# A change to a kernel

A Trainium2 kernel in Tile. Each change is traced through the code before it is run; then its result is given, and at the end why.

## The inputs

The reference program's inputs, by name, type and shape:

~~~text
L0_attn_x: float32 [8, 1024, 256]
L0_attn_Wq: float32 [256, 256]
L0_attn_bq: float32 [256]
L0_attn_Wk: float32 [256, 256]
L0_attn_bk: float32 [256]
L0_attn_Wv: float32 [256, 256]
L0_attn_bv: float32 [256]
L0_attn_Wo: float32 [256, 256]
L0_attn_bo: float32 [256]
L0_ffn_w_freq_real: float32 [256, 256]
L0_ffn_w_freq_imag: float32 [256, 256]
L0_ffn_bias: float32 [256]
L1_attn_W_kqv: float32 [256, 768]
L1_attn_m: float32 [16, 1, 1]
L1_ffn_ln1_weight: float32 [256]
L1_ffn_ln1_bias: float32 [256]
L1_ffn_ln2_weight: float32 [256]
L1_ffn_ln2_bias: float32 [256]
L1_ffn_qkv_weight: float32 [512, 256]
L1_ffn_proj_weight: float32 [256, 256]
L1_ffn_router_weight: float32 [256, 8]
L1_ffn_moe_w1: float32 [8, 256, 1024]
L1_ffn_moe_w2: float32 [8, 1024, 256]
~~~

## The kernel

This version passes the check below. Parts that the changes do not touch are left out, as marked.

~~~python
# ... lines 1 to 3 stand in the diff
from concourse import mybir
from concourse.masks import make_identity
from concourse._compat import with_exitstack
F32 = mybir.dt.float32
BF16 = mybir.dt.bfloat16
I32 = mybir.dt.int32
AF = mybir.ActivationFunctionType
ALU = mybir.AluOpType
AX = mybir.AxisListType
PSUM = bass.MemoryType.PSUM
DRAM = bass.MemoryType.DRAM
P = 128
EPS = 1e-5
# ... lines 17 to 49 left out
):
    nc = tc.nc
    N, S, D = x.shape
    H = m1.shape[1] * 4
    HD = D // H
    E, _, F = w1.shape
    NB = S // P
    NT = N * NB
    CAP = -(-(N * S * 2 * 5) // (E * 4))
    GS = 512 if CAP % 512 == 0 else P
    SH = min(S, 512)
    TG = min(NB, 4)
    NHG = H // 4
    ctx.enter_context(nc.allow_non_contiguous_dma(reason="small parameter layouts"))
    const = ctx.enter_context(tc.tile_pool(name="const", bufs=1))
    dram = ctx.enter_context(tc.tile_pool(name="dram", bufs=1, space=DRAM))
    small = ctx.enter_context(tc.tile_pool(name="small", bufs=4))
    def big(name):
        return bigs[-1].tile([P, 1024], F32, tag="big", name=name)
    quarters, bigs = [], []
    def quarter(name):
        return quarters[-1].tile([P, 512], F32, tag="s", name=name)
    xmid = dram.tile([N * S, D], F32, tag="xmid", name="xmid")
# ... lines 73 to 76 left out
    def load_col(ap, name, pool=const):
        t = pool.tile([P, 2], F32, tag=name, name=name)
        nc.gpsimd.dma_start(out=t, in_=ap.rearrange("(c p) -> p c", p=P))
        return t
    def load_row(ap, name, width, pool=const):
        t = pool.tile([P, width], F32, tag=name, name=name)
        nc.gpsimd.dma_start(out=t, in_=ap.partition_broadcast(P))
# ... lines 84 to 90 stand in the diff
    wq_s = load_w(wq0, "wq_s", D, early)
    wo_s = load_w(wo0, "wo_s", D, early)
    wqk_s = early.tile([P, 2, 2, 512], F32, tag="wqk_s", name="wqk_s")
    nc.scalar.dma_start(out=wqk_s, in_=wqk1.rearrange("(c p) t f -> p c t f", p=P))
    wv1_s = load_w(wv1, "wv1_s", D, early)
    bq_c = load_col(bq0, "bq_c", early)
    bk_c = load_col(bk0, "bk_c", early)
    bv_c = load_col(bv0, "bv_c", early)
    bo_r = load_row(bo0, "bo_r", D, early)
    fb_r = load_row(fbias, "fb_r", D, early)
    m_c = early.tile([P, NHG], F32, tag="m_c", name="m_c")
    nc.gpsimd.dma_start(out=m_c, in_=m1)
    kpos = early.tile([P, S], F32, tag="kpos", name="kpos")
    nc.sync.dma_start(out=kpos, in_=pos[0])
    qpos = early.tile([P, S], F32, tag="qpos", name="qpos")
    nc.sync.dma_start(out=qpos, in_=pos[1])
# ... lines 107 to 111 left out
    ident = const.tile([P, P], F32, tag="ident", name="ident")
    make_identity(nc, ident)
    mhalf = const.tile([P, max(N, NB)], F32, tag="mhalf", name="mhalf")
    nc.gpsimd.memset(mhalf, -0.5)
    ident_h = early.tile([P, P], BF16, tag="ident_h", name="ident_h")
    nc.vector.tensor_copy(out=ident_h, in_=ident)
    masks = []
    for name, way in (("late_keys", 1), ("early_queries", -1)):
# ... lines 120 to 132 left out
        masks.append(t)
# ... lines 134 to 138 left out
    for e in range(E):
        nc.sync.dma_start(
            out=xg[e * CAP : (e + 1) * CAP, :].rearrange("(p r) d -> p r d", p=P),
            in_=zero.unsqueeze(1).to_broadcast([P, CAP // P, D]),
        )
    state = {"flip": 0}
    def evacuate(dst, src):
        state["flip"] ^= 1
        if state["flip"]:
            nc.vector.tensor_copy(out=dst, in_=src)
        else:
            nc.scalar.copy(out=dst, in_=src)
    def evacuate_affine(dst, src, w, b):
        state["flip"] ^= 1
        if state["flip"]:
            nc.vector.tensor_scalar(
                out=dst, in0=src, scalar1=w, scalar2=b, op0=ALU.mult, op1=ALU.add
            )
        else:
            nc.scalar.activation(dst, src, AF.Identity, bias=b, scale=w)
    def transpose_blocks(dst, src, nblk, name, affine=None):
        for c in range(2):
            for j0 in range(0, nblk, 4):
                jn = min(4, nblk - j0)
                pt = quarter(f"{name}_{c}_{j0}")
                for j in range(jn):
                    nc.tensor.transpose(
                        pt[:, j * P : (j + 1) * P],
                        src[:, j0 + j, c * P : (c + 1) * P],
                        ident,
                    )
                d = dst[:, c, j0 * P : (j0 + jn) * P]
                if affine is None:
                    evacuate(d, pt[:, : jn * P])
                else:
                    w, b = affine
                    evacuate_affine(d, pt[:, : jn * P], w[:, c : c + 1], b[:, c : c + 1])
    def layernorm(outs, ins, name):
        g = len(ins)
        st = small.tile([P, g, 6], F32, tag="ln_st", name=f"{name}_st", padded_shape=[P, 8, 6])
        mv = small.tile([P, g, 2], F32, tag="ln_mv", name=f"{name}_mv", padded_shape=[P, 8, 2])
        rs = small.tile([P, g], F32, tag="ln_rs", name=f"{name}_rs", padded_shape=[P, 8])
        for i in range(g):
            nc.vector.bn_stats(out=st[:, i, :], in_=ins[i])
            nc.vector.bn_aggr(out=mv[:, i, :], in_=st[:, i, :])
        nc.gpsimd.tensor_scalar(
            out=rs, in0=mv[:, :, 1], scalar1=EPS, scalar2=None, op0=ALU.add
        )
        nc.gpsimd.tensor_tensor(out=rs, in0=rs, in1=mhalf[:, :g], op=ALU.pow)
        for i in range(g):
            nc.vector.tensor_scalar(
                out=outs[i],
                in0=ins[i],
                scalar1=mv[:, i, 0:1],
                scalar2=rs[:, i : i + 1],
                op0=ALU.subtract,
                op1=ALU.mult,
            )
    def token_matmul(ps, lhs_t, j0, jn, rhs, width=D):
        for j in range(jn):
            for c in range(2):
                nc.tensor.matmul(
                    ps[:, j * width : (j + 1) * width],
                    lhsT=lhs_t[:, c, (j0 + j) * P : (j0 + j + 1) * P],
                    rhs=rhs[:, c, :],
                    start=(c == 0),
                    stop=(c == 1),
                )
    def feature_matmul(ps, rhs_t, w, o0):
        for s0 in range(0, S, SH):
            for c in range(2):
                nc.tensor.matmul(
                    ps[:, s0 : s0 + SH],
                    lhsT=w[:, c, o0 : o0 + P],
                    rhs=rhs_t[:, c, s0 : s0 + SH],
                    start=(c == 0),
                    stop=(c == 1),
                )
    weff = early.tile([P, 2, D], F32, tag="weff", name="weff")
    with tc.tile_pool(name="dftp", bufs=1) as dp:
# ... lines 219 to 224 left out
        for t, terms in enumerate((((0, 0), (1, 1)), ((1, 0), (0, 2)))):
            for kc in range(2):
                pt = quarter(f"dft_{t}_{kc}")
# ... lines 228 to 239 left out
        for dc in range(2):
# ... lines 241 to 248 left out
                        start=(n_mm == 0),
                        stop=(n_mm == 3),
                    )
                    n_mm += 1
            nc.vector.tensor_copy(out=weff[:, dc, :], in_=pt[:, :D])
    VE = 32
    with (
# ... lines 256 to 263 stand in the diff
        tc.tile_pool(name="outs", bufs=2) as outp,
# ... lines 265 to 272 stand in the diff
            t = valp.tile([P, NB, H, VE], F32, tag=f"vv{u}", name=f"vv{u}")
            nc.gpsimd.memset(t, 0.0)
            nc.gpsimd.memset(t[:, :, :, HD : HD + 1], 1.0)
            vvs.append(t)
            t = valp.tile([P, NB, P], F32, tag=f"nm{u}", name=f"nm{u}")
            nc.gpsimd.memset(t, 0.0)
            nms.append(t)
# ... lines 280 to 443 stand in the diff
                (0, ((3, 0), (2, 0), (1, 0), (0, 0))),
                (512, ((7, 0), (7, 1), (6, 0), (5, 0), (4, 0), (6, 1), (5, 1), (4, 1))),
            )
# ... lines 447 to 453 stand in the diff
            diag = k0 + kn == (i + 1) * P
            for u in range(2):
                r0 = 32 * (2 * pair + u)
                nc.tensor.matmul(
                    ps[:, u, :kn],
                    lhsT=qt[r0 : r0 + 32, i * P : (i + 1) * P],
                    rhs=kt[r0 : r0 + 32, k0 : k0 + kn],
# ... lines 461 to 463 left out
            def rest():
# ... lines 465 to 467 left out
                    )
                nc.vector.tensor_reduce(
                    out=mxs[g % 2][:, i, 2 * pair : 2 * pair + 2, half],
                    in_=ps[:, :, :kn],
                    axis=AX.X,
                    op=ALU.max,
# ... lines 474 to 489 stand in the diff
            nc.vector.tensor_tensor(
                out=qt1[:, i0 * P : (i0 + 4) * P],
                in0=pt,
                in1=qt[:, i0 * P : (i0 + 4) * P],
# ... lines 494 to 500 stand in the diff
            diag = kb * P >= q0
            for u in range(2):
                r0 = 32 * (2 * pair + u)
                nc.tensor.matmul(
                    st[:, u, :w],
                    lhsT=kt[r0 : r0 + 32, kb * P : (kb + 1) * P],
                    rhs=qt1[r0 : r0 + 32, q0 + off : q0 + 512],
# ... lines 508 to 510 left out
            pT = ptp.tile([P, 2, 512], F32, tag="pT", name=f"pT{n}_{g}_{q0}_{kb}_{pair}")
            def rest():
# ... lines 513 to 516 left out
                nc.scalar.activation(pT[:, :, :w], st[:, :, :w], AF.Exp)
            return pT, rest
        pvs = {}
        def products(n, g, q0, kb, tiles):
            if kb == 0:
                pvs[n, g, q0] = ps_pv.tile([P, 512], F32, tag="pv", name=f"pv{n}_{g}_{q0}")
            pv, vv = pvs[n, g, q0], vvs[n % 2]
            off = max(0, kb * P - q0)
            for hh in range(4):
                nc.tensor.matmul(
                    pv[32 * hh : 32 * hh + 32, off:512],
                    lhsT=vv[:, kb, 4 * g + hh, :],
                    rhs=tiles[hh // 2][:, hh % 2, : 512 - off],
                    start=(kb == 0),
# ... lines 531 to 539 stand in the diff
                nc.tensor.transpose(
                    po[:, k * P : (k + 1) * P], o[:, k * P : (k + 1) * P], ident
                )
            po4 = po.rearrange("p (i h e) -> p i h e", h=4, e=VE)
            rs = stat.tile([P, 4, 4], F32, tag="rsum", name=f"rs{n}_{g}_{q0}")
            nc.vector.reciprocal(out=rs, in_=po4[:, :, :, HD])
            ah = outp.tile([P, 4, 4, HD], F32, tag="ah", name=f"ah{n}_{g}_{q0}")
            nc.vector.tensor_tensor(
                out=ah,
                in0=po4[:, :, :, :HD],
# ... lines 550 to 555 stand in the diff
                out=xh_, in0=xh_, in1=ah.rearrange("p i h d -> p i (h d)"), op=ALU.add
# ... lines 557 to 572 stand in the diff
                    rests = []
                    if cur:
                        tiles[pair], r = weights(*cur, q0, kb, 1 - pair)
                        rests.append(r)
                    if nxt:
# ... lines 578 to 617 stand in the diff
    wqkv_s = load_w(wqkv, "wqkv_s", 512)
    wproj_s = load_w(wproj, "wproj_s", D)
    xpool = ctx.enter_context(tc.tile_pool(name="xres", bufs=1))
    xh = []
    for j in range(NB):
        t = xpool.tile([P, N, D], F32, tag=f"x{j}", name=f"xh{j}")
        nc.sync.dma_start(
            out=t, in_=xmid.rearrange("(n j p) d -> j p n d", j=NB, p=P)[j]
        )
        xh.append(t)
    logits = const.tile([P, N, NB, E], F32, tag="logits", name="logits")
    route = ctx.enter_context(tc.tile_pool(name="route", bufs=1))
# ... lines 630 to 632 left out
    with ExitStack() as disp:
        xmp = disp.enter_context(tc.tile_pool(name="xm", bufs=1))
        xm = [
            xmp.tile([P, N, D], F32, tag=f"xm{j}", name=f"xm{j}") for j in range(NB)
        ]
        with (
            tc.tile_pool(name="lT", bufs=2) as ltp,
            tc.tile_pool(name="qd", bufs=2) as qdp,
            tc.tile_pool(name="prod", bufs=2) as prp,
            tc.tile_pool(name="sc", bufs=1) as scp,
        ):
            QH = 4
            for j in range(NB):
                here = [xh[j][:, n, :] for n in range(N)]
                mine = [xm[j][:, n, :] for n in range(N)]
                layernorm(mine, here, f"ln1_{j}")
# ... lines 649 to 651 left out
                kv = qdp.tile([P, N, D], F32, tag="kv", name=f"kv{j}")
                for s0 in range(0, N, 2):
                    ps = big(f"qkv{j}_{s0}")
                    for s in range(2):
                        for c in range(2):
                            nc.tensor.matmul(
                                ps[:, s * 512 : (s + 1) * 512],
                                lhsT=lT[:, c, (s0 + s) * P : (s0 + s + 1) * P],
# ... lines 660 to 664 left out
                    nc.scalar.copy(out=qq[:, s0 : s0 + 2, :], in_=ps3[:, :, :D])
                    nc.scalar.copy(out=kv[:, s0 : s0 + 2, :], in_=ps3[:, :, D:])
                def by_kv(a):
                    return a.rearrange("p s (g r d) -> p s g r d", r=2, d=HD)
                kv4 = kv.rearrange("p s (t g d) -> p s t g d", t=2, d=HD)
                keys, values = kv4[:, :, 0], kv4[:, :, 1]
                sc = scp.tile([P, N, N, H], F32, tag="sc", name=f"sc{j}")
                nc.gpsimd.memset(sc, NEG * HD**0.5)
                for b in range(N):
                    for s0 in range(b, N, QH):
                        sn = min(QH, N - s0)
                        pr = prp.tile([P, QH, D], F32, tag="pr", name=f"pr{j}_{b}_{s0}")
                        for r in range(2):
                            nc.vector.tensor_tensor(
                                out=by_kv(pr[:, :sn, :])[:, :, :, r, :],
                                in0=by_kv(qq[:, s0 : s0 + sn, :])[:, :, :, r, :],
                                in1=keys[:, s0 - b : s0 - b + sn],
                                op=ALU.mult,
                            )
                        nc.vector.tensor_reduce(
                            out=sc[:, b, s0 : s0 + sn, :],
                            in_=pr[:, :sn, :].rearrange("p s (h d) -> p s h d", d=HD),
                            axis=AX.X,
                            op=ALU.add,
                        )
                scf = sc.rearrange("p b s h -> p b (s h)")
                mx = scp.tile([P, N * H], F32, tag="mx", name=f"mx{j}")
# ... lines 692 to 694 left out
                nc.vector.tensor_tensor(
                    out=scf,
                    in0=scf,
                    in1=mx.unsqueeze(1).to_broadcast([P, N, N * H]),
                    op=ALU.subtract,
                )
                nc.scalar.activation(scf, scf, AF.Exp, scale=1.0 / HD**0.5)
                nc.vector.tensor_reduce(
                    out=mx, in_=sc.rearrange("p b s h -> p (s h) b"), axis=AX.X, op=ALU.add
                )
                nc.vector.reciprocal(out=mx, in_=mx)
                nc.vector.tensor_tensor(
                    out=scf,
                    in0=scf,
                    in1=mx.unsqueeze(1).to_broadcast([P, N, N * H]),
                    op=ALU.mult,
                )
                acc = qdp.tile([P, N, D], F32, tag="qa", name=f"acc{j}")
                for b in range(N):
                    for s0 in range(b, N, QH):
                        sn = min(QH, N - s0)
# ... lines 716 to 771 left out
        with tc.tile_pool(name="rt", bufs=1) as rt:
# ... lines 773 to 786 left out
            before = rt.tile([P, P], F32, tag="before", name="before")
# ... lines 788 to 912 left out
    with (
        tc.tile_pool(name="we", bufs=2) as we,
        tc.tile_pool(name="xe", bufs=3) as xe,
        tc.tile_pool(name="he", bufs=2) as he,
# ... lines 917 to 958 left out
    with tc.tile_pool(name="yg", bufs=8) as yg:
        outv = out.rearrange("n (j p) d -> j p n d", p=P)
        for j in range(NB):
            blocks = [xh[j][:, n, :] for n in range(N)]
# ... lines 963 to 985 left out
def _laid_out(inputs):
    import numpy as np
    g = {k: np.ascontiguousarray(v) for k, v in inputs.items()}
    D = g["L0_attn_Wq"].shape[0]
    H = g["L1_attn_m"].shape[0]
    HD = D // H
# ... lines 992 to 994 left out
    S = g["L0_attn_x"].shape[1]
    at = np.arange(S)
# ... lines 997 to 1052 left out
~~~

## The check

Each version is built for the chip and then run in the instruction-level simulator with its race detector on. The run must end, and the outputs must be finite and agree with the reference within bounds. A version can fail by a data race, a semaphore race, a deadlock, NaN or inf, wrong values, a read of memory that it has not written, or a refusal by the build. The simulator fills memory that was never written with NaN and refuses most reads of bytes that still belong to an earlier tile. Tile gives a tile its slot at its first write; tiles of one tag take their slots in the order in which the code first writes them, while other ready work may be reordered; a deadlock over slots is found when the kernel is built. The race detector takes semaphore waits and drains, with what follows from them, as order. Queue order serves between TensorE's matmuls and transposes, except in the row-tile case below; on another engine it does not order a compute instruction's write after an earlier compute instruction's read, whatever the distance. It also counts as data races, when nothing orders them, two engines on one PSUM bank and 32-partition quadrant, reads included; two matmuls from different row tiles of one tiling mode into one bank and quadrant; and two Pool instructions in which different Q7 cores both read or both write the same 16 partitions, the cores being counted from each operand's start partition. A wait on an engine's compute instruction covers its earlier compute instructions. Most reads of SBUF or PSUM bytes last written under another tensor's name are refused, padding included.

## Change 1, to the kernel above

~~~diff
--- before.py
+++ after.py
@@ -1,3 +1,4 @@
+from collections import deque
 from contextlib import ExitStack
 import concourse.bass as bass
 import concourse.tile as tile
@@ -84,7 +85,6 @@
         return t
     first = ExitStack()
     quarters.append(first.enter_context(tc.tile_pool(name="ps_s1", bufs=1, space=PSUM)))
-    bigs.append(first.enter_context(tc.tile_pool(name="ps_b1", bufs=1, space=PSUM)))
     early = first.enter_context(tc.tile_pool(name="early", bufs=1))
     wk_s = load_w(wk0, "wk_s", D, early)
     wv_s = load_w(wv0, "wv_s", D, early)
@@ -256,8 +256,9 @@
         tc.tile_pool(name="xr", bufs=2) as xrp,
         tc.tile_pool(name="xT", bufs=2) as xtp,
         tc.tile_pool(name="rows", bufs=4) as rows,
+        tc.tile_pool(name="halves", bufs=3) as halves,
         tc.tile_pool(name="keys", bufs=6) as keyp,
-        tc.tile_pool(name="query", bufs=5) as queryp,
+        tc.tile_pool(name="query", bufs=4) as queryp,
         tc.tile_pool(name="query1", bufs=2) as query1p,
         tc.tile_pool(name="vals", bufs=1) as valp,
         tc.tile_pool(name="pT", bufs=4) as ptp,
@@ -265,8 +266,11 @@
         tc.tile_pool(name="stat", bufs=2) as stat,
         tc.tile_pool(name="ps_st", bufs=1, space=PSUM) as ps_st,
         tc.tile_pool(name="ps_mx", bufs=1, space=PSUM) as ps_mx,
+        tc.tile_pool(name="ps_bank", bufs=2, space=PSUM) as ps_bank,
         tc.tile_pool(name="ps_pv", bufs=1, space=PSUM) as ps_pv,
-        tc.manual_schedule(engines={nc.tensor.engine}),
+        tc.manual_schedule(
+            engines={nc.tensor.engine, nc.scalar.engine, nc.vector.engine, nc.gpsimd.engine}
+        ),
     ):
         vvs, nms, mxs = [], [], []
         for u in range(2):
@@ -280,164 +284,325 @@
             t = valp.tile([P, NB, 4, 2], F32, tag=f"mx{u}", name=f"mx{u}")
             nc.gpsimd.memset(t, -3.0e38)
             mxs.append(t)
-        def row(name):
-            return rows.tile([P, 1024], F32, tag="row", name=name)[:, :S]
-        def elu(ps, bias, name):
-            z = row(f"{name}_z")
-            nc.scalar.activation(z, ps[:, :S], AF.Identity, bias=bias)
-            e = row(f"{name}_e")
-            nc.vector.tensor_scalar(out=e, in0=z, scalar1=0.0, scalar2=None, op0=ALU.min)
-            nc.scalar.activation(e, e, AF.Exp)
-            nc.vector.scalar_tensor_tensor(
-                out=z, in0=e, scalar=-1.0, in1=z, op0=ALU.add, op1=ALU.max
-            )
-            return z
+        queue = {e: deque() for e in ("SP", "PE", "ACT", "DVE", "POOL")}
+        now = [0]
+        class Task:
+            def __init__(self, engine, cost, fn, needs=()):
+                self.engine, self.cost, self.fn, self.needs = engine, cost, fn, list(needs)
+                self.step = None
+                queue[engine].append(self)
+            def ready(self):
+                return all(
+                    t.step is not None and (t.engine == self.engine or t.step < now[0])
+                    for t in self.needs
+                )
+        class Done:
+            engine, step = None, None
+        def issue(budget):
+            now[0] += 1
+            for e, q in queue.items():
+                spent = 0.0
+                while q and spent < budget[e] and q[0].ready():
+                    t = q.popleft()
+                    t.fn()
+                    t.step = now[0]
+                    spent += t.cost
+        class Ring:
+            def __init__(self, pool, tag, shape, bufs):
+                self.pool, self.tag, self.shape, self.bufs = pool, tag, shape, bufs
+                self.uses = []
+            def take(self, name):
+                use = Use(self, name)
+                self.uses.append(use)
+                if len(self.uses) > self.bufs:
+                    use.free = self.uses.pop(0).readers
+                return use
+        class Use:
+            def __init__(self, ring, name):
+                self.ring, self.name, self.tile = ring, name, None
+                self.free, self.readers = [], []
+            def get(self):
+                if self.tile is None:
+                    r = self.ring
+                    self.tile = r.pool.tile(r.shape, F32, tag=r.tag, name=self.name)
+                return self.tile
+        norms = Ring(stat, "norms", [P, 4, 9], 4)
+        sumr = Ring(stat, "sums", [P, 4], 4)
+        xr = Ring(xrp, "x", [P, NB, D], 2)
+        bank = Ring(ps_bank, "bank", [P, 512], 2)
+        row = Ring(rows, "row", [P, 1024], 4)
+        half_row = Ring(halves, "half", [P, 512], 3)
+        tall = Ring(xtp, "xT", [P, 2, S], 2)
+        keyr = Ring(keyp, "keys", [P, 1024], 6)
+        queryr = Ring(queryp, "query", [P, 1024], 4)
         xs, keys, queries, queries1 = {}, {}, {}, {}
+        def norm_tasks(xn, name, needs):
+            out = []
+            for j0 in range(0, NB, 4):
+                use = norms.take(f"{name}_{j0}")
+                stats = []
+                for i in range(4):
+                    def stat_(i=i, j0=j0, use=use):
+                        t = use.get()
+                        nc.vector.bn_stats(out=t[:, i, 0:6], in_=xn.get()[:, j0 + i, :])
+                        nc.vector.bn_aggr(out=t[:, i, 6:8], in_=t[:, i, 0:6])
+                    stats.append(Task("DVE", 0.57, stat_, needs[j0 + i] + use.free))
+                def root(use=use):
+                    t = use.get()
+                    rs = t[:, :, 8]
+                    nc.gpsimd.tensor_scalar(
+                        out=rs, in0=t[:, :, 7], scalar1=EPS, scalar2=None, op0=ALU.add
+                    )
+                    nc.gpsimd.tensor_tensor(out=rs, in0=rs, in1=mhalf[:, :4], op=ALU.pow)
+                r = Task("POOL", 2.0, root, stats)
+                for i in range(4):
+                    def apply(i=i, j0=j0, use=use):
+                        b = xn.get()[:, j0 + i, :]
+                        nc.gpsimd.tensor_scalar(
+                            out=b,
+                            in0=b,
+                            scalar1=use.get()[:, i, 6:7],
+                            scalar2=use.get()[:, i, 8:9],
+                            op0=ALU.subtract,
+                            op1=ALU.mult,
+                        )
+                    out.append([Task("POOL", 0.4, apply, [r])])
+                    use.readers += out[-1]
+            return out
+        def transpose_tasks(xn, name, needs):
+            use = tall.take(name)
+            made = []
+            for j0 in range(0, NB, 4):
+                made.append([])
+                for c in range(2):
+                    ps = bank.take(f"{name}_{c}_{j0}")
+                    def turn(ps=ps, c=c, j0=j0):
+                        for j in range(4):
+                            nc.tensor.transpose(
+                                ps.get()[:, j * P : (j + 1) * P],
+                                xn.get()[:, j0 + j, c * P : (c + 1) * P],
+                                ident,
+                            )
+                    t = Task("PE", 0.66, turn, ps.free + sum(needs[j0 : j0 + 4], []))
+                    def out(ps=ps, c=c, j0=j0):
+                        nc.scalar.copy(
+                            out=use.get()[:, c, j0 * P : (j0 + 4) * P], in_=ps.get()
+                        )
+                    t = Task("ACT", 0.58, out, [t, *use.free])
+                    ps.readers.append(t)
+                    made[-1].append(t)
+            return use, made
+        def feature_tasks(ps, s0, use, weight, needs):
+            for c in range(2):
+                def mm(c=c):
+                    nc.tensor.matmul(
+                        ps.get(),
+                        lhsT=weight(c),
+                        rhs=use.get()[:, c, s0 : s0 + 512],
+                        start=(c == 0),
+                        stop=(c == 1),
+                    )
+                t = Task("PE", 0.87, mm, ps.free + needs)
+                use.readers.append(t)
+            return t
+        def token_tasks(ps, j0, use, weight, needs):
+            for j in range(2):
+                def mm(j=j):
+                    for c in range(2):
+                        nc.tensor.matmul(
+                            ps.get()[:, j * D : (j + 1) * D],
+                            lhsT=use.get()[:, c, (j0 + j) * P : (j0 + j + 1) * P],
+                            rhs=weight[:, c, :],
+                            start=(c == 0),
+                            stop=(c == 1),
+                        )
+                t = Task("PE", 0.87, mm, ps.free + needs)
+                use.readers.append(t)
+            return t
+        def elu_tasks(name, use, made, w, bias, hc):
+            z, e = row.take(f"{name}_z"), row.take(f"{name}_e")
+            parts = []
+            for s0 in range(0, S, 512):
+                ps = bank.take(f"{name}_{s0}")
+                t = feature_tasks(
+                    ps, s0, use, lambda c: w[:, c, hc * P : (hc + 1) * P], made[s0 // 512]
+                )
+                def out(ps=ps, s0=s0):
+                    nc.scalar.activation(
+                        z.get()[:, s0 : s0 + 512], ps.get(), AF.Identity, bias=bias
+                    )
+                t = Task("ACT", 0.6, out, [t, *z.free])
+                ps.readers.append(t)
+                parts.append(t)
+            def low():
+                nc.vector.tensor_scalar(
+                    out=e.get(), in0=z.get(), scalar1=0.0, scalar2=None, op0=ALU.min
+                )
+            t = Task("DVE", 0.7, low, parts + e.free)
+            t = Task("ACT", 1.05, lambda: nc.scalar.activation(e.get(), e.get(), AF.Exp), [t])
+            def join():
+                nc.vector.scalar_tensor_tensor(
+                    out=z.get(), in0=e.get(), scalar=-1.0, in1=z.get(), op0=ALU.add, op1=ALU.max
+                )
+            return z, e, Task("DVE", 1.23, join, [t])
         def pre(n):
-            xn = xrp.tile([P, NB, D], F32, tag="x", name=f"x{n}")
-            nc.sync.dma_start(out=xn, in_=x[n].rearrange("(j p) d -> p j d", p=P))
-            xs[n] = xn
-            blocks = [xn[:, j, :] for j in range(NB)]
-            xT = xtp.tile([P, 2, S], F32, tag="xT", name=f"xTa{n}")
-            transpose_blocks(xT, xn, NB, f"ta{n}")
-            yield
-            vT = xtp.tile([P, 2, S], F32, tag="xT", name=f"vT{n}")
+            xs[n] = xn = xr.take(f"x{n}")
+            def load():
+                nc.sync.dma_start(out=xn.get(), in_=x[n].rearrange("(j p) d -> p j d", p=P))
+            made = [[Task("SP", 1.0, load, xn.free)]] * NB
+            xT, made = transpose_tasks(xn, f"xTa{n}", made)
+            vT = tall.take(f"vT{n}")
+            v_made = []
             for hc in range(2):
-                sums = stat.tile([P, 2], F32, tag="sums", name=f"sums{n}_{hc}")
-                ps = big(f"k{n}_{hc}")
-                feature_matmul(ps, xT, wk_s, hc * P)
-                kf = elu(ps, bk_c[:, hc : hc + 1], f"k{n}_{hc}")
-                kk = row(f"kk{n}_{hc}")
-                nc.vector.tensor_scalar(
-                    out=kk,
-                    in0=kf,
-                    scalar1=1.0,
-                    scalar2=None,
-                    op0=ALU.add,
-                    op1=ALU.add,
-                    accum_out=sums[:, 0:1],
-                )
-                yield
-                ps = big(f"v{n}_{hc}")
-                feature_matmul(ps, xT, wv_s, hc * P)
-                nc.vector.scalar_tensor_tensor(
-                    out=kf,
-                    in0=ps[:, :S],
-                    scalar=bv_c[:, hc : hc + 1],
-                    in1=kk,
-                    op0=ALU.add,
-                    op1=ALU.mult,
-                    accum_out=sums[:, 1:2],
-                )
-                yield
-                ps = big(f"q{n}_{hc}")
-                feature_matmul(ps, xT, wq_s, hc * P)
-                qf = elu(ps, bq_c[:, hc : hc + 1], f"q{n}_{hc}")
-                nc.vector.tensor_scalar(out=qf, in0=qf, scalar1=1.0, scalar2=None, op0=ALU.add)
-                z = row(f"zz{n}_{hc}")
-                nc.vector.tensor_scalar(
-                    out=z,
-                    in0=qf,
-                    scalar1=sums[:, 0:1],
-                    scalar2=1e-6,
-                    op0=ALU.mult,
-                    op1=ALU.add,
-                )
-                nc.vector.reciprocal(out=z, in_=z)
-                nc.vector.scalar_tensor_tensor(
-                    out=vT[:, hc, :],
-                    in0=qf,
-                    scalar=sums[:, 1:2],
-                    in1=z,
-                    op0=ALU.mult,
-                    op1=ALU.mult,
-                )
-                yield
-            for j0 in range(0, NB, TG):
-                ps = big(f"o{n}_{j0}")
-                token_matmul(ps, vT, j0, TG, wo_s)
-                g = rows.tile([P, 1024], F32, tag="row", name=f"g{n}_{j0}")
-                g3 = g[:, : TG * D].rearrange("p (j d) -> p j d", d=D)
-                nc.vector.tensor_tensor(
-                    out=g3,
-                    in0=ps[:, : TG * D].rearrange("p (j d) -> p j d", d=D),
-                    in1=bo_r.unsqueeze(1).to_broadcast([P, TG, D]),
-                    op=ALU.add,
-                )
-                nc.scalar.activation(g[:, : TG * D], g[:, : TG * D], AF.Gelu_apprx_tanh)
-                nc.gpsimd.tensor_tensor(
-                    out=xn[:, j0 : j0 + TG, :], in0=xn[:, j0 : j0 + TG, :], in1=g3, op=ALU.add
-                )
-                yield
-            layernorm(blocks, blocks, f"lna{n}")
-            yield
-            xT = xtp.tile([P, 2, S], F32, tag="xT", name=f"xTb{n}")
-            transpose_blocks(xT, xn, NB, f"tb{n}")
-            yield
-            for j0 in range(0, NB, TG):
-                ps = big(f"f{n}_{j0}")
-                token_matmul(ps, xT, j0, TG, weff)
-                g = rows.tile([P, 1024], F32, tag="row", name=f"fg{n}_{j0}")
-                g3 = g[:, : TG * D].rearrange("p (j d) -> p j d", d=D)
-                nc.vector.tensor_tensor(
-                    out=g3,
-                    in0=ps[:, : TG * D].rearrange("p (j d) -> p j d", d=D),
-                    in1=fb_r.unsqueeze(1).to_broadcast([P, TG, D]),
-                    op=ALU.add,
-                )
-                nc.gpsimd.tensor_tensor(
-                    out=xn[:, j0 : j0 + TG, :], in0=xn[:, j0 : j0 + TG, :], in1=g3, op=ALU.add
-                )
-                yield
-            layernorm(blocks, blocks, f"lnb{n}")
-            yield
-            xT = xtp.tile([P, 2, S], F32, tag="xT", name=f"xTc{n}")
-            transpose_blocks(xT, xn, NB, f"tc{n}")
-            yield
-            vv = vvs[n % 2]
-            for j0 in range(0, NB, TG):
-                ps = big(f"vv{n}_{j0}")
-                token_matmul(ps, xT, j0, TG, wv1_s)
-                nc.scalar.copy(
-                    out=vv[:, j0 : j0 + TG, :, :HD],
-                    in_=ps[:, : TG * D].rearrange("p (j h d) -> p j h d", j=TG, d=HD),
-                )
-                yield
+                sums = sumr.take(f"sums{n}_{hc}")
+                z, e, t = elu_tasks(f"k{n}_{hc}", xT, made, wk_s, bk_c[:, hc : hc + 1], hc)
+                def plus(z=z, e=e, sums=sums):
+                    nc.scalar.activation(
+                        e.get(), z.get(), AF.Identity, bias=1.0, accum_out=sums.get()[:, 0:1]
+                    )
+                kk = Task("ACT", 1.25, plus, [t, *sums.free])
+                kv = []
+                for s0 in range(0, S, 512):
+                    ps = bank.take(f"v{n}_{hc}_{s0}")
+                    t = feature_tasks(
+                        ps, s0, xT, lambda c, hc=hc: wv_s[:, c, hc * P : (hc + 1) * P], made[s0 // 512]
+                    )
+                    def times(ps=ps, s0=s0, z=z, e=e, sums=sums, hc=hc):
+                        nc.vector.scalar_tensor_tensor(
+                            out=z.get()[:, s0 : s0 + 512],
+                            in0=ps.get(),
+                            scalar=bv_c[:, hc : hc + 1],
+                            in1=e.get()[:, s0 : s0 + 512],
+                            op0=ALU.add,
+                            op1=ALU.mult,
+                            accum_out=sums.get()[:, 1 + s0 // 512 : 2 + s0 // 512],
+                        )
+                    t = Task("DVE", 0.8, times, [t, kk])
+                    ps.readers.append(t)
+                    kv.append(t)
+                z.readers += kv
+                e.readers += kv
+                def total(sums=sums):
+                    u = sums.get()
+                    nc.gpsimd.tensor_tensor(
+                        out=u[:, 3:4], in0=u[:, 1:2], in1=u[:, 2:3], op=ALU.add
+                    )
+                kv = Task("POOL", 0.2, total, kv)
+                z, e, t = elu_tasks(f"q{n}_{hc}", xT, made, wq_s, bq_c[:, hc : hc + 1], hc)
+                def plus(z=z):
+                    nc.gpsimd.tensor_scalar(
+                        out=z.get(), in0=z.get(), scalar1=1.0, scalar2=None, op0=ALU.add
+                    )
+                def scaled(z=z, e=e, sums=sums):
+                    nc.gpsimd.tensor_scalar(
+                        out=e.get(),
+                        in0=z.get(),
+                        scalar1=sums.get()[:, 0:1],
+                        scalar2=1e-6,
+                        op0=ALU.mult,
+                        op1=ALU.add,
+                    )
+                t = Task("POOL", 1.12, plus, [t])
+                zz = Task("POOL", 1.12, scaled, [t, kk])
+                for s0 in range(0, S, 256):
+                    def over(s0=s0, e=e):
+                        r = e.get()[:, s0 : s0 + 256]
+                        nc.vector.reciprocal(out=r, in_=r)
+                    r = Task("DVE", 1.65, over, [zz])
+                for s0 in range(0, S, 512):
+                    def value(s0=s0, z=z, e=e, sums=sums, hc=hc):
+                        nc.vector.scalar_tensor_tensor(
+                            out=vT.get()[:, hc, s0 : s0 + 512],
+                            in0=z.get()[:, s0 : s0 + 512],
+                            scalar=sums.get()[:, 3:4],
+                            in1=e.get()[:, s0 : s0 + 512],
+                            op0=ALU.mult,
+                            op1=ALU.mult,
+                        )
+                    t = Task("DVE", 0.69, value, [r, kv, *vT.free])
+                    v_made.append(t)
+                    for u in (z, e, sums):
+                        u.readers.append(t)
+            def added(name, use, weight, bias, needs, gelu):
+                out = []
+                for j0 in range(0, NB, 2):
+                    ps = bank.take(f"{name}{n}_{j0}")
+                    g = half_row.take(f"{name}g{n}_{j0}")
+                    t = token_tasks(ps, j0, use, weight, needs)
+                    def shifted(ps=ps, g=g):
+                        nc.vector.tensor_tensor(
+                            out=g.get().rearrange("p (j d) -> p j d", d=D),
+                            in0=ps.get().rearrange("p (j d) -> p j d", d=D),
+                            in1=bias.unsqueeze(1).to_broadcast([P, 2, D]),
+                            op=ALU.add,
+                        )
+                    t = Task("DVE", 0.69, shifted, [t, *g.free])
+                    ps.readers.append(t)
+                    if gelu:
+                        def act(g=g):
+                            nc.scalar.activation(g.get(), g.get(), AF.Gelu_apprx_tanh)
+                        t = Task("ACT", 0.58, act, [t])
+                    def plus(g=g, j0=j0):
+                        nc.gpsimd.tensor_tensor(
+                            out=xn.get()[:, j0 : j0 + 2, :],
+                            in0=xn.get()[:, j0 : j0 + 2, :],
+                            in1=g.get().rearrange("p (j d) -> p j d", d=D),
+                            op=ALU.add,
+                        )
+                    t = Task("POOL", 1.2, plus, [t])
+                    g.readers.append(t)
+                    out += [[t], [t]]
+                return out
+            made = added("o", vT, wo_s, bo_r, v_made, True)
+            made = norm_tasks(xn, f"lna{n}", made)
+            xT, made = transpose_tasks(xn, f"xTb{n}", made)
+            made = added("f", xT, weff, fb_r, made[0] + made[1], False)
+            made = norm_tasks(xn, f"lnb{n}", made)
+            xT, made = transpose_tasks(xn, f"xTc{n}", made)
+            for j0 in range(0, NB, 2):
+                ps = bank.take(f"vv{n}_{j0}")
+                t = token_tasks(ps, j0, xT, wv1_s, made[j0 // 4])
+                def out(ps=ps, j0=j0):
+                    nc.scalar.copy(
+                        out=vvs[n % 2][:, j0 : j0 + 2, :, :HD],
+                        in_=ps.get().rearrange("p (j h d) -> p j h d", j=2, d=HD),
+                    )
+                t = Task("ACT", 0.6, out, [t])
+                ps.readers.append(t)
             for g in range(NHG):
+                keys[n, g], queries[n, g] = keyr.take(f"kt{n}_{g}"), queryr.take(f"qt{n}_{g}")
                 for t in (1, 0):
-                    ps = big(f"qk{n}_{t}_{g}")
-                    for s0 in range(0, S, SH):
-                        for c in range(2):
-                            nc.tensor.matmul(
-                                ps[:, s0 : s0 + SH],
-                                lhsT=wqk_s[:, c, t, g * P : (g + 1) * P],
-                                rhs=xT[:, c, s0 : s0 + SH],
-                                start=(c == 0),
-                                stop=(c == 1),
-                            )
-                    if t == 0:
-                        qt = queryp.tile([P, 1024], F32, tag="query", name=f"qt{n}_{g}")
-                        nc.vector.scalar_tensor_tensor(
-                            out=qt[:, :S],
-                            in0=qpos,
-                            scalar=m_c[:, g : g + 1],
-                            in1=ps[:, :S],
-                            op0=ALU.mult,
-                            op1=ALU.add,
-                        )
-                        queries[n, g] = qt
-                    else:
-                        kt = keyp.tile([P, 1024], F32, tag="keys", name=f"kt{n}_{g}")
-                        nc.vector.scalar_tensor_tensor(
-                            out=kt[:, :S],
-                            in0=ps[:, :S],
-                            scalar=1.0 / D**0.5,
-                            in1=kpos,
-                            op0=ALU.mult,
-                            op1=ALU.add,
-                        )
-                        keys[n, g] = kt
-                    yield
+                    dst = keys[n, g] if t else queries[n, g]
+                    for s0 in range(0, S, 512):
+                        ps = bank.take(f"qk{n}_{t}_{g}_{s0}")
+                        mm = feature_tasks(
+                            ps,
+                            s0,
+                            xT,
+                            lambda c, t=t, g=g: wqk_s[:, c, t, g * P : (g + 1) * P],
+                            made[s0 // 512],
+                        )
+                        def out(ps=ps, s0=s0, t=t, g=g, dst=dst):
+                            if t:
+                                nc.vector.scalar_tensor_tensor(
+                                    out=dst.get()[:, s0 : s0 + 512],
+                                    in0=ps.get(),
+                                    scalar=1.0 / D**0.5,
+                                    in1=kpos[:, s0 : s0 + 512],
+                                    op0=ALU.mult,
+                                    op1=ALU.add,
+                                )
+                            else:
+                                nc.vector.scalar_tensor_tensor(
+                                    out=dst.get()[:, s0 : s0 + 512],
+                                    in0=qpos[:, s0 : s0 + 512],
+                                    scalar=m_c[:, g : g + 1],
+                                    in1=ps.get(),
+                                    op0=ALU.mult,
+                                    op1=ALU.add,
+                                )
+                        ev = Task("DVE", 0.69, out, [mm, *dst.free])
+                        ps.readers.append(ev)
         PIECES = [
             ((q0, kb), mx)
             for q0, order in (
@@ -447,7 +612,7 @@
             for kb, mx in enumerate(order)
         ]
         def maxima(n, g, i, half, pair):
-            kt, qt = keys[n, g], queries[n, g]
+            kt, qt = keys[n, g].get(), queries[n, g].get()
             k0 = 512 * half
             kn = min(512, (i + 1) * P - k0)
             ps = ps_mx.tile([P, 2, 512], F32, tag="mx", name=f"s{n}_{g}_{i}_{half}_{pair}")
@@ -474,16 +639,18 @@
                 )
             return rest
         def shift(n, g, i0):
-            nm, qt = nms[g % 2], queries[n, g]
+            nm, qt = nms[g % 2], queries[n, g].get()
             if i0 == 0:
                 queries1[n, g] = query1p.tile([P, 1024], F32, tag="query1", name=f"qu{n}_{g}")
             qt1 = queries1[n, g]
+            yield
             nc.vector.tensor_reduce(
                 out=nm[:, i0 : i0 + 4, :].rearrange("p i (h e) -> p i h e", e=32)[:, :, :, HD],
                 in_=mxs[g % 2][:, i0 : i0 + 4],
                 axis=AX.X,
                 op=ALU.max,
             )
+            yield
             pt = quarter(f"nt{n}_{g}_{i0}")
             for k in range(4):
                 nc.tensor.transpose(pt[:, k * P : (k + 1) * P], nm[:, i0 + k, :], ident)
@@ -494,7 +661,7 @@
                 op=ALU.add,
             )
         def weights(n, g, q0, kb, pair):
-            kt, qt1 = keys[n, g], queries1[n, g]
+            kt, qt1 = keys[n, g].get(), queries1[n, g]
             off = max(0, kb * P - q0)
             w = 512 - off
             st = ps_st.tile([P, 2, 512], F32, tag="st", name=f"st{n}_{g}_{q0}_{kb}_{pair}")
@@ -531,9 +698,10 @@
                     stop=(kb == q0 // P + 3),
                 )
         def close(n, g, q0):
-            xn, pv = xs[n], pvs.pop((n, g, q0))
+            xn, pv = xs[n].get(), pvs.pop((n, g, q0))
             o = outp.tile([P, 512], F32, tag="o", name=f"ov{n}_{g}_{q0}")
             nc.scalar.copy(out=o, in_=pv)
+            yield
             yield
             po = quarter(f"po{n}_{g}_{q0}")
             for k in range(4):
@@ -550,6 +718,7 @@
                 in1=rs.unsqueeze(3).to_broadcast([P, 4, 4, HD]),
                 op=ALU.mult,
             )
+            yield
             i0 = q0 // P
             xh_ = xn[:, i0 : i0 + 4, g * 4 * HD : (g + 1) * 4 * HD]
             nc.gpsimd.tensor_tensor(
@@ -557,16 +726,21 @@
             )
         def after(n):
             xn = xs.pop(n)
-            blocks = [xn[:, j, :] for j in range(NB)]
-            layernorm(blocks, blocks, f"lnc{n}")
-            nc.sync.dma_start(
-                out=xmid[n * S : (n + 1) * S, :].rearrange("(j p) d -> p j d", p=P), in_=xn
-            )
-        def drain(steps):
-            for _ in steps:
-                pass
-        def run(cur, nxt, ahead, share):
-            waiting, closing, done = [], iter(()), 0.0
+            made = norm_tasks(xn, f"lnc{n}", [[]] * NB)
+            def store():
+                nc.sync.dma_start(
+                    out=xmid[n * S : (n + 1) * S, :].rearrange("(j p) d -> p j d", p=P),
+                    in_=xn.get(),
+                )
+            xn.readers.append(Task("SP", 1.0, store, sum(made, [])))
+        SHARE = {"SP": 9.0, "PE": 0.8, "ACT": 0.7, "DVE": 0.9, "POOL": 1.5}
+        AMPLE = {"SP": 9.0, "PE": 9.0, "ACT": 9.0, "DVE": 9.0, "POOL": 9.0}
+        staged, waiting = [], []
+        def advance():
+            for s_ in list(staged):
+                if next(s_, 0) == 0:
+                    staged.remove(s_)
+        def run(cur, nxt, last):
             tiles = {}
             for k, ((q0, kb), (i, half)) in enumerate(PIECES):
                 for pair in range(2):
@@ -578,40 +752,44 @@
                         rests.append(maxima(*nxt, i, half, pair))
                     for r in rests:
                         r()
-                    if pair == 0:
-                        next(closing, None)
-                        if waiting:
-                            products(*waiting.pop(0))
-                            if k == 4:
-                                closing = close(*cur, 0)
-                                next(closing)
-                    else:
+                    advance()
+                    if pair == 0 and waiting:
+                        w = waiting.pop(0)
+                        products(*w)
+                        if w[3] == w[2] // P + 3:
+                            staged.append(close(*w[:3]))
+                            next(staged[-1])
+                    elif pair == 1:
                         if cur:
                             waiting.append((*cur, q0, kb, (tiles[1], tiles[0])))
-                        if nxt and k == 5:
-                            shift(*nxt, 0)
-                    done += share / 24
-                    while done >= 1:
-                        next(ahead, None)
-                        done -= 1
-            if nxt:
-                shift(*nxt, 4)
-            if cur:
-                products(*waiting.pop(0))
-                for _ in close(*cur, 512):
-                    pass
-        for _ in pre(0):
-            pass
-        run(None, (0, 0), iter(()), 0)
+                        if nxt and k in (3, 11):
+                            staged.append(shift(*nxt, 0 if k == 3 else 4))
+                            next(staged[-1])
+                    if cur and cur[1] == 0 and k == 3 and pair == 0:
+                        if cur[0] > 0:
+                            after(cur[0] - 1)
+                        if cur[0] + 1 < N:
+                            pre(cur[0] + 1)
+                    behind = len(queue["PE"]) > last - (2 * k + pair)
+                    issue({**SHARE, "PE": 1.7} if behind else SHARE)
+        def drain():
+            while any(queue.values()):
+                issue(AMPLE)
+        pre(0)
+        drain()
+        run(None, (0, 0), 0)
         for n in range(N):
-            ahead = pre(n + 1) if n + 1 < N else iter(())
             for g in range(NHG):
                 if g == NHG - 1:
-                    for _ in ahead:
-                        pass
+                    drain()
                 nxt = (n, g + 1) if g + 1 < NHG else (n + 1, 0)
-                run((n, g), nxt if nxt[0] < N else None, ahead, 10 if g < NHG - 1 else 0)
-            after(n)
+                run((n, g), nxt if nxt[0] < N else None, 24 * (NHG - 1 - g))
+        products(*waiting.pop(0))
+        staged.append(close(N - 1, NHG - 1, 512))
+        while staged:
+            advance()
+        after(N - 1)
+        drain()
     first.close()
     quarters.append(ctx.enter_context(tc.tile_pool(name="ps_s2", bufs=2, space=PSUM)))
     bigs.append(ctx.enter_context(tc.tile_pool(name="ps_b2", bufs=2, space=PSUM)))
~~~

### Trace

1. Hunks in order.
- Imports `deque`.
- Drops PSUM pool `ps_b1`, one `big` slot of [128,1024] fp32, 2 banks.
- Adds SBUF pool `halves` (bufs 3); `query` goes from 5 to 4 slots.
- Adds `ps_bank` (bufs 2, PSUM); `manual_schedule` now covers TensorE, ScalarE, VectorE and GpSimd.
- Rewrites `pre` as `Task`s emitted by `issue`, with `Ring`s over tags norms, sums, x, bank, row, half, xT, keys, query. Several ops move to GpSimd and ScalarE.
- `maxima`, `shift`, `weights`, `close` use `.get()` and gain `yield`s.
- `after`, `run` and the main loop are rewritten; `shift(*nxt, 0)` moves from `k == 5` to `k == 3`.

2. PSUM, with S=1024, NB=8, D=256 as `PIECES` and the two chunks imply. Banks: `ps_s1` 1, `ps_st` 2, `ps_mx` 2, `ps_bank` 2×1, `ps_pv` 1, total 8. The rewritten phase no longer calls `big`. The lines between the two hunks that might call it (219 to 248) are partly left out; the printed one uses `quarter`. Eight banks fit.

3. SBUF and ring sizes. `halves` adds 6 KiB per partition and `query` gives back 4 KiB, so growth is small. The rings norms and sums count 4, while `stat` has `bufs=2`. Can the real slot wait block an in-order queue?
- norms: use 2 (`lnb_0`) takes the slot of use 0, whose GpSimd `apply` tasks are ancestors of its `needs`. Uses 0 and 1 fill both slots and are released by GpSimd tasks that wait only on their own statistics.
- `after(n-1)` queues two uses ahead of `pre(n+1)`. On VectorE and GpSimd the FIFO `queue` keeps creation order, so releases precede the next first writes.
- sums: use 2 belongs to the next sequence. Its ScalarE writer depends on the new `x` load, and the releasing `value` tasks were emitted at an earlier `drain()`.

No cycle forms here.

4. The Python scheduler. Every entry of `needs` and `free` is a task created earlier, and each engine queue pops in creation order, so the oldest pending task always becomes ready at the next `now`. `drain()` ends. `use.free` is the `readers` list object itself. For `xr`, `after(cur[0] - 1)` appends the store before `pre(cur[0] + 1)` builds the `load` task, which copies it. The load of x(n+1) is therefore emitted after the store of x(n-1).

5. `query` with 4 slots and empty `readers`. The 24 steps per group times `NHG - 1 - g` and `mxs` shape fit NHG groups of four heads; with HD below `VE = 32` and D=256, HD=16 gives H=16, NHG=4. In `pre(n+1)`, qt(n+1,0) needs the slot of qt(n,0), last read by `shift` at the end of run (n-1,3). qt(n+1,3) needs the slot of qt(n,3), read by `maxima` and `shift(…,4)` in run (n,2). That last `shift` is staged at k=11, pair 1 and still has its `in1=qt` read unemitted when `drain()` runs before g=3. If the VectorE write of qt(n+1,3) is emitted in that drain, it stands in the fixed VectorE order ahead of the instruction that frees its slot. Count the live query tiles at that write: qt(n+1,0), (n+1,1), (n+1,2) are written and read only from run (n,3) onward, and qt(n,3) awaits its `shift`. All four slots are held, and qt(n+1,3) is a fifth tile.

6. Timing of that `shift`. At k=11, pair 1, `advance()` runs first, then `staged.append(shift(*nxt, 4))` and `next(staged[-1])` run only to the first `yield`. The reduce, the transposes and `nc.vector.tensor_tensor(out=qt1[...], in0=pt, in1=qt[...])` need two more `advance()` calls. `run` returns after `issue`. The loop then reaches `if g == NHG - 1: drain()`, and `drain` calls only `issue(AMPLE)`, never `advance`. All tasks of `pre(n+1)` are therefore emitted before run (n,3) begins, including `ev` for `dst = queries[n+1, 3]`, whose `dst.free` is an empty list. The remaining read of qt(n,3) is emitted at k=0, pair 1 of run (n,3).

7. Following it for n=0. VectorE order: the write of qt(1,3), later the `shift` add that reads qt(0,3). The write needs a slot. The slot of qt(0,3) is released only after that later add; the other three are released only after `maxima` and `shift` of sequence 1, later still on VectorE. `manual_schedule` now names `nc.vector.engine`, so the add is not expected to move ahead. The old fifth slot absorbed this, and there `shift(*nxt, 4)` also finished inside `run`. The argument is independent of the value of NHG being exactly 4 only in part: with NHG=4 the count is 3+1 held; with NHG=2 it would fit. The old `bufs=5` and `keys` at 6 agree with NHG=4 (four new tiles plus one or two live). This is a cycle over slots, which the build finds.

8. `keys` with 6 slots. At the drain kt(n,3) is live, and kt(n,2) has had all its `weights` calls emitted in run (n,2). Four new tiles plus these two make six, so this tag has room.

9. `shift(*nxt, 0)` at k=3. Blocks 3, 2, 1, 0 are reduced at k=0 to 3, and the pair-1 `rest` runs before staging. Blocks 0 to 3 of `mxs` are complete. Half 1 of those blocks keeps the −3e38 fill. `query1` has 2 slots for the current and next group, which suffices.

10. Deferred `products` and `close`. At k=4 the piece (0,3) is popped and `close` emits its copy of `pv` at once, before the next `pv` tile is written at k=5. The last piece (512,7) is popped at k=0 of the next run. Its `close` proceeds on advances at k0p1, k1p0, k1p1 and adds into `xn` at k1p1 or k2p0, before `after` at k=3. `vvs[n % 2]` is rewritten by `pre(n+2)` only after run (n+1,0), k=3. These orders hold. `quarter` uses by `shift` and `close` each finish within one `advance`.

11. Operands. GpSimd ops touch only SBUF tiles. `times` and the query op take one PSUM input each. `sums` columns 0 to 2 are written by accumulator outputs before `total` and `scaled` read them. `e` holds elu+1 after `plus`, and the arithmetic matches the old form. Whether the builder accepts `bias=1.0` together with `accum_out`, or GpSimd pointer scalars, the Trainium skill does not say; a refusal there is possible but not shown.

12. Weighing. The slot cycle on tag `query` follows from printed lines for every n below N−1, given NHG=4 and a fixed VectorE order. It is met at build time, before any simulated race. A builder refusal of a new operand is only possible. The forecast is a deadlock over `query` slots found when the kernel is built.

Verdict before the run: it deadlocks (chance of passing: 14 in 100).

### Result

The version deadlocked.

~~~text
DeadlockException: Deadlock detected!
Tile x2_2884 (needed by I-2885, InstDMACopy from kernel.py::451) is waiting for a slot of tag 'x' of pool 'xr' (bufs=2); all of that tag's slots are held by x0_251, x1_890.
Tile qt1_3_2259 (needed by I-2260, InstTensorScalarPtr from kernel.py::596) is waiting for a slot of tag 'query' of pool 'query' (bufs=4); all of that tag's slots are held by qt0_3_640, qt1_0_2205, qt1_1_2223, qt1_2_2241.
Tile s1_0_3_0_1_2286 (needed by I-2287, InstMatmult from kernel.py::622) is waiting for a slot of tag 'mx' of pool 'ps_mx' (bufs=1); all of that tag's slots are held by s1_0_3_0_0_2266.
If the tiles on a line above must be live at the same time, raise bufs= for their tag or give some of them another tag.
  line 1227, in kernel: with tile.TileContext(nc) as tc:
~~~

## Trying a fix

Steps 5 to 7 found it: qt1_3_2259 is the fifth tile, with qt0_3_640 held for the unfinished shift(0, 3, 4). The x2_2884 and s1_0_3_0_1_2286 lines follow from the blocked VectorE order. The staged shift must be finished before drain().

~~~diff
--- before.py
+++ after.py
@@ -782,4 +782,6 @@
             for g in range(NHG):
                 if g == NHG - 1:
+                    while staged:
+                        advance()
                     drain()
                 nxt = (n, g + 1) if g + 1 < NHG else (n + 1, 0)
~~~

The loop emits the reduce, the transposes and the last read of qt0_3_640 ahead of the drained writes, so four query slots suffice without more SBUF. Tiles qt1_0 to qt1_3 are numbered 18 apart, exactly one group's tasks, so these writes fall inside the drain and not inside run. The maxima it reads are already emitted. A later sequence on a faster pace, or a race in the new tasks that the deadlock hid, remains the risk. Chance of passing: 77 in 100.

The patched version passed the check.

The run confirms that four `query` slots suffice once the staged read precedes the drain; the patched version was not run on a chip. The patch cures the fault and gives up only the spread of that `shift` into run (n,3). "exactly one group's tasks" is false: a group has 12 tasks, and six tiles make up the 18. Uses in `queryr` still get no readers, so inside `run` only the pace keeps `issue` from emitting a `query` write before the read that frees its slot.

## Why change 1 failed

A first write waits for a released slot. Where `manual_schedule` fixes an engine's order, the read that releases the slot must therefore not stand behind that write on the same engine, nor depend on an instruction that does. Here both are VectorE instructions, so the read must be emitted first. The rule comes from the message together with the emission order of `drain()`, which never calls `advance()`.

Before the change, `shift(*nxt, 4)` finished inside `run`, a fifth slot stood free, and the order of VectorE was not fixed.

On a chip. The build stops while the instructions are being ordered, so no program exists and nothing reaches a chip.

The trace in hindsight. Steps 6 and 7 hold and, with the count in step 5, decided it.

Step 5 has one false clause: qt(n,0) "last read by `shift` at the end of run (n-1,3)". That read is emitted at k=0, pair 1 of run (n,0). Step 1 also overstates: only `shift` and `close` gain `yield`s; `maxima` and `weights` gain only `.get()`. Step 10's "k1p1 or k2p0" is k=1, pair 1.

Step 5 guessed NHG=4 from HD=16; the tile names in the message agree with NHG=4. Step 7 assumed that `manual_schedule` fixes the VectorE order; the deadlock bears it out. Step 2 rested on left-out lines for `big`; the patched version builds without `ps_b1`. Step 11's doubt is settled: the patched version keeps `bias=1.0` with `accum_out` and the GpSimd pointer scalars, so the builder accepts them. That step was also wrong about the Trainium skill: its page "ScalarE activation tables: per-element evaluation and per-set limits" lists an immediate bias and the accumulator output among what the instruction takes.

To carry over. When a change lowers a tag's `bufs`, defers a read behind a `yield`, or puts an engine under `manual_schedule`, count the tag's live tiles at each first write in emission order. Check that the read which frees the slot neither stands behind that write in a fixed engine order nor depends on an instruction that does, especially around a flush such as `drain()`.
